# A change to a kernel

A Trainium2 kernel in raw Bass. Each change is traced through the code before it is run; then its result is given, and at the end why.

## The inputs

The reference program's inputs, by name, type and shape:

~~~text
x: float32 [32, 128, 128]
ctx_1024: float32 [32, 128, 128]
L0_attn_Wq: float32 [128, 128]
L0_attn_bq: float32 [128]
L0_attn_Wk: float32 [128, 32]
L0_attn_bk: float32 [32]
L0_attn_Wv: float32 [128, 32]
L0_attn_bv: float32 [32]
L0_attn_ln_g: float32 [128]
L0_attn_ln_b: float32 [128]
L0_attn_Wo: float32 [128, 128]
L0_attn_bo: float32 [128]
L0_xattn_w_norm: float32 [128]
L0_xattn_w_q: float32 [128, 128]
L0_xattn_b_q: float32 [128]
L0_xattn_w_kv: float32 [256, 128]
L0_xattn_b_kv: float32 [256]
L0_xattn_w_out: float32 [128, 128]
L0_xattn_b_out: float32 [128]
L0_ffn_ln1_w: float32 [128]
L0_ffn_ln2_w: float32 [128]
L0_ffn_wqkv: float32 [192, 128]
L0_ffn_wo: float32 [128, 128]
L0_ffn_gate_w: float32 [8, 128]
L0_ffn_w13: float32 [8, 512, 128]
L0_ffn_w2: float32 [8, 128, 256]
~~~

## The kernel

This version passes the check below. Parts that the changes do not touch are left out, as marked.

~~~python
from contextlib import ExitStack
import concourse.bass as bass
from concourse import mybir
P = 128
F32 = mybir.dt.float32
F32R = mybir.dt.float32r
BF16 = mybir.dt.bfloat16
U32 = mybir.dt.uint32
ALU = mybir.AluOpType
ACT = mybir.ActivationFunctionType
AX = mybir.AxisListType
HD = 8
SLOT = 32
NEG = -1e30
EPS = 1e-5
SCALE = HD ** -0.5
STREAMS = 4
KINDS = 3
STEPS = STREAMS * KINDS
SELF, CROSS, ROPE = range(KINDS)
def kind_of(n):
    return (n % STEPS) // STREAMS
def program(nc, x, ctx_in, w_self, w_crossq, w_crosskv, w_rope, w_out, bias_rows, feat_cols, tables, ident_in,
            mask_in, gate_in, w13_in, w2_in, out):
    NB = x.shape[0]
    ITER = NB // STREAMS
    E = gate_in.shape[1]
    F = w13_in.shape[1] // (2 * E)
    FC = F // P
    N = STREAMS * P
    with ExitStack() as ctx:
        def sb(name, shape, dt=F32):
            return ctx.enter_context(nc.sbuf_tensor(name, shape, dt))
        def ps(name):
            return ctx.enter_context(nc.psum_tensor(name, [P, 512], F32))
        def sem(name):
            return ctx.enter_context(nc.semaphore(name))
# ... lines 38 to 42 left out
        bias = sb("bias", [P, 832])
        b_self, b_cross = bias[:, 0:192], bias[:, 192:576]
        b_out = [bias[:, 576:704], bias[:, 704:832]]
        feat = sb("feat", [P, 5])
# ... lines 47 to 62 left out
        XL = [sb(f"XL{j}", [P, P]) for j in range(STREAMS)]
        CL = [sb(f"CL{j}", [P, P]) for j in range(STREAMS)]
        XS = [sb(f"XS{j}", [P, P]) for j in range(STREAMS)]
        H = [sb(f"H{j}", [P, P]) for j in range(STREAMS)]
        XB = [sb(f"XB{j}", [P, P]) for j in range(STREAMS)]
        xTs = sb("xTs", [P, P])
        cTs = sb("cTs", [P, P])
        T = sb("T", [P, 2 * P])
        T3 = sb("T3", [P, 5, 3, SLOT])
        rope1 = sb("rope1", [P, 20, HD])
        rope2 = sb("rope2", [P, 20, HD])
        VG = [sb(f"VG{b}", [P, 4, SLOT]) for b in range(2)]
        VC = [sb(f"VC{b}", [P, 16, SLOT]) for b in range(2)]
        Qs = [sb(f"Qs{b}", [P, 512], F32R) for b in range(2)]
        K1 = sb("K1", [P, P], F32R)
        Kz = [sb(f"Kz{b}", [P, 4, P], F32R) for b in range(2)]
        c_hi = sb("c_hi", [P, 2, P], F32R)
        c_lo = sb("c_lo", [P, 2, P], F32R)
        Qhi = [sb(f"Qhi{b}", [P, 4, P], F32R) for b in range(2)]
        Qlo = [sb(f"Qlo{b}", [P, 4, P], F32R) for b in range(2)]
        Khi = [sb(f"Khi{b}", [P, 4, P], F32R) for b in range(2)]
        Klo = [sb(f"Klo{b}", [P, 4, P], F32R) for b in range(2)]
        Mbd = [sb(f"Mbd{b}", [P, 4, P], F32R) for b in range(2)]
        negmax = sb("negmax", [P, 4, 4])
        MxG = sb("MxG", [P, 4, P])
        MxC = sb("MxC", [P, 16, HD])
        PT = [sb(f"PT{c}", [P, 512]) for c in range(4)]
        OTs = sb("OTs", [P, 512])
# ... lines 91 to 94 left out
        R = sb("R", [P, P])
# ... lines 96 to 115 left out
        lg2 = sb("lg2", [P, 4, E])
        ex = sb("ex", [P, 4, E])
        hot = sb("hot", [P, 4, E])
        hot2 = sb("hot2", [P, 4, E])
        wsum = sb("wsum", [P, 4, 1])
        wrec = sb("wrec", [P, 4, 1])
        Wr = [sb(f"Wr{b}", [P, 4, E]) for b in range(2)]
        th = [sb(f"th{b}", [P, N]) for b in range(2)]
        sg = [sb(f"sg{b}", [P, N]) for b in range(2)]
        G = [sb(f"G{b}", [P, N]) for b in range(4)]
        yw = [sb(f"yw{b}", [P, 4, P]) for b in range(2)]
        acc = [sb(f"acc{b}", [P, 4, P]) for b in range(2)]
        st_f = sb("st_f", [P, 4, 6])
        mv_f = sb("mv_f", [P, 4, 2])
        rs_f = sb("rs_f", [P, 4, 2])
        fin = [sb(f"fin{b}", [P, 4, P]) for b in range(2)]
        bA, bQ, bC, bS0, bS1, bT0, bT1, bO = [ps(f"bank{k}") for k in range(8)]
        bS, bT = [bS0, bS1], [bT0, bT1]
        w_ld = sem("w_ld")
# ... lines 135 to 141 left out
        W_ALL = 16 * 11
        per_step = {}
        def step_sem(name, *counts):
            s = sem(name)
            per_step[s] = counts if len(counts) > 1 else counts * KINDS
            return s
# ... lines 148 to 152 left out
        hi_done = step_sem("hi_done", 1)
        lo_done = step_sem("lo_done", 1)
        kz_done = step_sem("kz_done", 1)
        kz_pool = step_sem("kz_pool", 0, 1, 0)
        s_done = step_sem("s_done", 4)
        s_max = step_sem("s_max", 4)
# ... lines 159 to 161 left out
        m_evac = step_sem("m_evac", 1)
# ... lines 163 to 180 left out
        def level(s, i, n, m=None):
            counts = per_step[s]
            i, n = i + n // STEPS, n % STEPS
            if m is None:
                m = counts[kind_of(n)]
            return i * STREAMS * sum(counts) + sum(counts[kind_of(a)] for a in range(n)) + m
        def exists(i, n):
            if not isinstance(i, int):
                return True
            return 0 <= i * STEPS + n < ITER * STEPS
        def v3(ap, b):
            return ap.rearrange("p (a b) -> p a b", b=b)
        def rep(ap, k):
            return ap.unsqueeze(1).to_broadcast([ap.shape[0], k, ap.shape[1]])
        def last(ap, k):
            return ap.unsqueeze(2).to_broadcast([ap.shape[0], ap.shape[1], k])
        def thrice(ap):
            return v3(ap, SLOT).unsqueeze(2).to_broadcast([P, 5, 3, SLOT])
        block = ctx.enter_context(nc.Block())
        per_group = {}
        def p2(name, per_iter):
            s = sem(name)
            per_group[s] = per_iter
            return s
# ... lines 205 to 230 left out
        def level2(s, i, m):
            return i * per_group[s] + m
        def past(i, k):
            return not isinstance(i, int) or i > 0 or k >= 0
# ... lines 235 to 273 left out
            def store(i, b):
                sp.wait_ge(fin_done, level2(fin_done, i, 4))
                sp.sem_inc(waits_carried, 1)
                sp.dma_start(out[bass.ds(i * STREAMS, STREAMS), :, :].rearrange("b s d -> s b d"),
                             fin[b][:, :, :]).then_inc(out_done[b], 16)
# ... lines 279 to 283 left out
        def run_slots(eng, slot):
            for n in range(STEPS):
                slot(0, n)
            with eng.Fori(1, ITER) as i:
                for n in range(STEPS):
                    slot(i, n)
            for n in range(3):
                slot(ITER, n)
        def run_groups(eng, body):
            body(0, 0, True)
            body(1, 1, True)
            with eng.Fori(1, ITER // 2 - 1) as h:
                body(h * 2, 0, True)
                body(h * 2 + 1, 1, True)
            body(ITER - 2, 0, True)
            body(ITER - 1, 1, False)
        INIT_POOL = 1
        INIT_DVE = 1
        @block.tensor
        def _(pe):
            mm = nc.tensor.matmul
            def A1(i, n):
                k, j = kind_of(n), n % STREAMS
                if k == SELF:
                    pe.wait_ge(x_ld[j], 16 * (i + 1))
                else:
                    pe.wait_ge(h_done, level(h_done, i, n - STREAMS))
                if exists(i, n - 1):
                    pe.wait_ge(lo_done, level(lo_done, i, n - 1))
                src = XL[j] if k == SELF else H[j]
                t = nc.tensor.transpose(bA[:, 0:P], src[:, :], ident[:, :])
                if k == CROSS:
                    pe.wait_ge(c_ld[j], 16 * (i + 1))
                    t = nc.tensor.transpose(bA[:, 2 * P:3 * P], CL[j][:, :], ident[:, :])
                t.then_inc(xT_done, 1)
            def A2(i, n):
                k = kind_of(n)
                pe.wait_ge(xT_evac, level(xT_evac, i, n))
                if k == CROSS:
                    mm(bA[:, P:2 * P], xTs[:, :], Wcq[:, :], start=True, stop=True)
                    t = mm(bA[:, 2 * P:4 * P], cTs[:, :], Wckv[:, :], start=True, stop=True)
                else:
                    t = mm(bA[:, P:P + 192], xTs[:, :], (Wself if k == SELF else Wrope)[:, :], start=True, stop=True)
                t.then_inc(qkv_done, 1)
            def A3(i, n):
                k = kind_of(n)
                pe.wait_ge(tok, level(tok, i, n))
                if exists(i, n - 1):
                    pe.wait_ge(m_evac, level(m_evac, i, n - 1))
                if k == CROSS:
                    nc.tensor.transpose(bQ[:, 0:P], T[:, 0:P], ident[:, :])
                    t = nc.tensor.transpose(bA[:, 0:P], T[:, P:2 * P], ident[:, :])
                else:
                    for g in range(4):
                        nc.tensor.transpose(bQ[0:96, P * g:P * g + P], T3[:, g, :, :], ident[:, :])
                    t = nc.tensor.transpose(bA[0:96, 0:P], T3[:, 4, :, :], ident[:, :])
                t.then_inc(qkT_done, 1)
            def A4(i, n):
                k, b = kind_of(n), n % 2
                pe.wait_ge(kz_done, level(kz_done, i, n))
                for g in range(4):
                    if exists(i, n - 1) or g >= 2:
                        pe.wait_ge(s_max, level(s_max, i, n, g - 1))
                    if k == CROSS:
                        t = mm(bS[g % 2][:, :], Qhi[b][:, g, :], Khi[b][:, :, :], start=True, stop=True)
                    else:
                        mm(bS[g % 2][:, :], Qs[b][0:96, P * g:P * g + P], Kz[b][0:96, :, :], start=True, stop=False)
                        t = mm(bS[g % 2][:, :], ident_b[:, :], mask_b[:, :, :], start=False, stop=True)
                    t.then_inc(s_done, 1)
            def A5(i, n):
                k = kind_of(n)
                pe.wait_ge(m_done, level(m_done, i, n))
                if k == CROSS:
                    t = nc.tensor.transpose(bQ[:, 0:P], MxC[:, :, :], ident[:, :])
                else:
                    for g in range(4):
                        t = nc.tensor.transpose(v3(bQ[:, :], P)[:, g, :], MxG[:, g, :], ident[:, :])
                t.then_inc(mT_done, 1)
            def B1(i, n, cs):
                k, b = kind_of(n), n % 2
                if 0 in cs:
                    pe.wait_ge(m_evac, level(m_evac, i, n))
                    if k == CROSS:
                        pe.wait_ge(kz_pool, level(kz_pool, i, n))
                for c in cs:
                    if exists(i, n - 1) or c >= 2:
                        pe.wait_ge(exp_done, level(exp_done, i, n, c - 1))
                    o = bT[c % 2][:, :]
                    if k == CROSS:
                        mm(o, Khi[b][:, c, :], Qhi[b][:, :, :], start=True, stop=False)
                        mm(o, Khi[b][:, c, :], Qlo[b][:, :, :], start=False, stop=False)
                        mm(o, Klo[b][:, c, :], Qhi[b][:, :, :], start=False, stop=False)
                        t = mm(o, ones_r[:, c, :], Mbd[b][:, :, :], start=False, stop=True)
                    else:
                        t = mm(o, Kz[b][:, c, :], Qs[b][:, :], start=True, stop=True)
                    t.then_inc(st_done, 1)
            def B2(i, n):
                k, b = kind_of(n), n % 2
                if exists(i, n - 1):
                    pe.wait_ge(ot_evac, level(ot_evac, i, n - 1))
                for c in range(4):
                    if k == CROSS:
                        pe.wait_ge(exp_done, level(exp_done, i, n, c + 1))
                        for h in range(4):
                            t = mm(bO[SLOT * h:SLOT * h + SLOT, P * c:P * c + P], VC[b][:, 4 * c + h, :],
                                   PT[c][:, P * h:P * h + P], start=True, stop=True, tile_position=(0, SLOT * h))
                    else:
                        pe.wait_ge(causal, level(causal, i, n, c + 1))
                        t = mm(bO[SLOT * c:SLOT * c + SLOT, :], VG[b][:, c, :], PT[c][:, :], start=True, stop=True,
                               tile_position=(0, SLOT * c))
                t.then_inc(pv_done, 1)
            def C1(i, n):
                pe.wait_ge(ot_evac, level(ot_evac, i, n))
                if exists(i, n - 1):
                    pe.wait_ge(res, level(res, i, n - 1))
                for g in range(4):
                    t = nc.tensor.transpose(v3(bC[:, :], P)[:, g, :], OTs[:, P * g:P * g + P], ident[:, :])
                t.then_inc(on_done, 1)
            def C2(i, n):
                pe.wait_ge(o_ready, level(o_ready, i, n))
                t = nc.tensor.transpose(bC[:, 0:P], (On2 if kind_of(n) == SELF else On)[:, :], ident[:, :])
                t.then_inc(oT_done, 1)
            def C3(i, n):
                pe.wait_ge(oT_evac, level(oT_evac, i, n))
                mm(bC[:, P:2 * P], OnT[:, :], Wout[:, kind_of(n), :], start=True, stop=True).then_inc(y_done, 1)
            def slot(i, n):
                a, b, c = exists(i, n), exists(i, n - 1), exists(i, n - 2)
                if a:
                    A1(i, n)
                if c:
                    C1(i, n - 2)
                if b:
                    B1(i, n - 1, [0, 1])
                if a:
                    A2(i, n)
                if b:
                    B1(i, n - 1, [2, 3])
                if c:
                    C2(i, n - 2)
                if a:
                    A3(i, n)
                if b:
                    B2(i, n - 1)
                if c:
                    C3(i, n - 2)
                if a:
                    A4(i, n)
                    A5(i, n)
            pe.wait_ge(w_ld, W_ALL)
            pe.wait_ge(init_pool, INIT_POOL)
            pe.wait_ge(init_dve, INIT_DVE)
            run_slots(pe, slot)
            def pre(i):
                pe.wait_ge(pre_h, level2(pre_h, i, 4))
                for t4 in range(4):
                    t = nc.tensor.transpose(v3(bQ[:, :], P)[:, t4, :], H2[:, t4, :], ident[:, :])
                t.then_inc(pre_t, 1)
            def router(i, b):
                pe.wait_ge(pre_lo, level2(pre_lo, i, 1))
                for t4 in range(4):
                    o = bC[:, E * t4:E * t4 + E]
                    lh, ll = hT_hi[b][:, P * t4:P * t4 + P], hT_lo[b][:, P * t4:P * t4 + P]
                    mm(o, lh, gate_r[:, 0, :], start=True, stop=False)
                    mm(o, lh, gate_r[:, 1, :], start=False, stop=False)
                    t = mm(o, ll, gate_r[:, 0, :], start=False, stop=True)
                t.then_inc(pre_g, 1)
            def unit(i, b, u):
                e, f = u // FC, u % FC
                for w in range(2):
                    o = (bS if w == 0 else bT)[u % 2][:, :]
                    if w == 0:
                        if past(i, u - 2):
                            pe.wait_ge(g_done, level2(g_done, i, u - 1))
                    col = (2 * e + w) * F + f * P
                    mm(o, w13_hi[:, col:col + P], hT_hi[b][:, :], start=True, stop=False)
                    mm(o, w13_hi[:, col:col + P], hT_lo[b][:, :], start=False, stop=False)
                    t = mm(o, w13_lo[:, col:col + P], hT_hi[b][:, :], start=False, stop=True)
                t.then_inc(xu_done, 1)
            def down(i, e):
                y = (bA, bO)[e % 2]
                pe.wait_ge(g_done, level2(g_done, i, FC * (e + 1)))
                if past(i, e - 2):
                    pe.wait_ge(yw_done, level2(yw_done, i, e - 1))
                for t4 in range(4):
                    for f in range(FC):
                        t = mm(y[:, P * t4:P * t4 + P], G[(FC * e + f) % 4][:, P * t4:P * t4 + P],
                               w2_f[:, (e * FC + f) * P:(e * FC + f + 1) * P], start=(f == 0), stop=(f == FC - 1))
                t.then_inc(y2_done, 1)
            def experts(i, b, more):
                for u in range(n_units):
                    unit(i, b, u)
                    if u % FC == 0 and u >= FC:
                        down(i, u // FC - 1)
                    if more and u == 5:
                        pre(i + 1)
                    if more and u == 7:
                        router(i + 1, 1 - b)
                down(i, E - 1)
# ... lines 482 to 487 left out
        def _(act):
            def cp(out_, in_, **kw):
                return nc.scalar.activation(out_, in_, ACT.Identity if kw else ACT.Copy, **kw)
            def A1(i, n):
                k = kind_of(n)
                act.wait_ge(xT_done, level(xT_done, i, n))
                if k == SELF:
                    t = cp(xTs[:, :], bA[:, 0:P])
                elif k == CROSS:
                    cp(xTs[:, :], bA[:, 0:P], scale=norm_x)
                    t = cp(cTs[:, :], bA[:, 2 * P:3 * P])
                else:
                    t = cp(xTs[:, :], bA[:, 0:P], scale=norm_1)
                t.then_inc(xT_evac, 1)
            def A3(i, n):
                k, b = kind_of(n), n % 2
                act.wait_ge(qkT_done, level(qkT_done, i, n))
                if k == CROSS:
                    cp(c_hi[:, 0, :], bQ[:, 0:P])
                    t = cp(c_hi[:, 1, :], bA[:, 0:P])
                else:
                    cp(Qs[b][0:96, :], bQ[0:96, :])
                    t = cp(K1[0:96, :], bA[0:96, 0:P])
                t.then_inc(hi_done, 1)
            def A5(i, n):
                if kind_of(n) != CROSS:
                    act.wait_ge(mT_done, level(mT_done, i, n))
                    cp(Qs[n % 2][96:128, :], bQ[96:128, :]).then_inc(m_evac, 1)
            def B1(i, n, cs):
                for c in cs:
                    act.wait_ge(st_done, level(st_done, i, n, c + 1))
                    nc.scalar.activation(PT[c][:, :], bT[c % 2][:, :], ACT.Exp, scale=SCALE).then_inc(exp_done, 1)
            def B2(i, n):
                act.wait_ge(pv_done, level(pv_done, i, n))
                cp(OTs[:, :], bO[:, :]).then_inc(ot_evac, 1)
            def C2(i, n):
                act.wait_ge(oT_done, level(oT_done, i, n))
                kw = dict(scale=ln_g, bias=ln_b) if kind_of(n) == SELF else {}
                cp(OnT[:, :], bC[:, 0:P], **kw).then_inc(oT_evac, 1)
            def slot(i, n):
                a, b, c = exists(i, n), exists(i, n - 1), exists(i, n - 2)
                if a:
                    A1(i, n)
                if b:
                    B1(i, n - 1, [0, 1, 2, 3])
                if c:
                    C2(i, n - 2)
                if a:
                    A3(i, n)
                if b:
                    B2(i, n - 1)
                if a:
                    A5(i, n)
            act.wait_ge(w_ld, W_ALL)
            run_slots(act, slot)
            act.wait_ge(w13_ld, 32)
            half = E * F
            for q in range(2):
                cp(w13_hi[:, half * q:half * q + half], w13_f[:, half * q:half * q + half]).then_inc(init_act, 1)
            def pre(i, b):
                act.wait_ge(pre_t, level2(pre_t, i, 1))
                cp(hT_hi[b][:, :], bQ[:, :], scale=norm_2).then_inc(pre_hi, 1)
            def route(i):
                act.wait_ge(rt, level2(rt, i, 10))
                nc.scalar.activation(ex[:, :, :], lg2[:, :, :], ACT.Exp).then_inc(rt_exp, 1)
            def experts(i, b, more):
                for u in range(n_units):
                    act.wait_ge(xu_done, level2(xu_done, i, u + 1))
                    if past(i, u - 2):
                        act.wait_ge(sg_done, level2(sg_done, i, u - 1))
                    nc.scalar.activation(th[u % 2][:, :], bS[u % 2][:, :], ACT.Tanh, scale=0.5).then_inc(tanh_done, 1)
                    if more and u == 5:
                        pre(i + 1, 1 - b)
                    if more and u == 9:
                        route(i + 1)
            pre(0, 0)
            route(0)
            run_groups(act, experts)
        @block.vector
        def _(dve):
            V = nc.vector
            def A2(i, n):
                k, b = kind_of(n), n % 2
                dve.wait_ge(qkv_done, level(qkv_done, i, n))
                if k == SELF:
                    V.tensor_tensor(T3[:, :, :, :], thrice(bA[:, P:P + 160]), thrice(b_self[:, 0:160]), ALU.add)
                    t = V.tensor_tensor(VG[b][:, :, 0:HD], v3(bA[:, P + 160:P + 192], HD), v3(b_self[:, 160:192], HD), ALU.add)
                    t.then_inc(tok, 1)
                elif k == CROSS:
                    V.tensor_tensor(T[:, :], bA[:, P:3 * P], b_cross[:, 0:2 * P], ALU.add)
                    t = V.tensor_tensor(VC[b][:, :, 0:HD], v3(bA[:, 3 * P:4 * P], HD), v3(b_cross[:, 2 * P:3 * P], HD), ALU.add)
                    t.then_inc(tok, 1)
                else:
                    src = v3(bA[:, P:P + 160], HD)
                    h = HD // 2
                    V.tensor_tensor(rope1[:, :, :], src, rep(cos_t, 20), ALU.mult).then_inc(tok, 1)
                    V.tensor_tensor(rope2[:, :, 0:h], src[:, :, h:HD], rep(sin_t[:, 0:h], 20), ALU.mult).then_inc(tok, 1)
                    t = V.tensor_tensor(rope2[:, :, h:HD], src[:, :, 0:h], rep(sin_t[:, h:HD], 20), ALU.mult)
                    V.tensor_copy(VG[b][:, :, 0:HD], v3(bA[:, P + 160:P + 192], HD))
                    t.then_inc(tok, 1)
                    dve.wait_ge(tok, level(tok, i, n, 3))
                    V.tensor_tensor(T3[:, :, :, :], thrice(rope1[:, :, :].rearrange("p a b -> p (a b)")),
                                        thrice(rope2[:, :, :].rearrange("p a b -> p (a b)")), ALU.add).then_inc(tok, 1)
            def A3(i, n):
                k, b = kind_of(n), n % 2
                dve.wait_ge(hi_done, level(hi_done, i, n))
                if k == CROSS:
                    V.tensor_tensor(c_lo[:, 0, :], bQ[:, 0:P], c_hi[:, 0, :].bitcast(F32), ALU.subtract)
                    t = V.tensor_tensor(c_lo[:, 1, :], bA[:, 0:P], c_hi[:, 1, :].bitcast(F32), ALU.subtract)
                    t.then_inc(lo_done, 1)
                    V.tensor_tensor(Qhi[b][:, :, :], rep(c_hi[:, 0, :].bitcast(F32), 4), last(same_c, P), ALU.mult)
                    t = V.tensor_tensor(Khi[b][:, :, :], rep(c_hi[:, 1, :].bitcast(F32), 4), last(same_r, P), ALU.mult)
                    t.then_inc(kz_done, 1)
                else:
                    V.tensor_tensor(Qs[b][32:64, :], bQ[32:64, :], Qs[b][32:64, :].bitcast(F32), ALU.subtract)
                    t = V.tensor_tensor(K1[64:96, :], bA[64:96, 0:P], K1[64:96, :].bitcast(F32), ALU.subtract)
                    t.then_inc(lo_done, 1)
                    dve.wait_ge(lo_done, level(lo_done, i, n))
                    t = V.tensor_tensor(Kz[b][0:96, :, :], rep(K1[0:96, :].bitcast(F32), 4), last(same_c[0:96, :], P), ALU.mult)
                    t.then_inc(kz_done, 1)
            def A4(i, n):
                k = kind_of(n)
                for g in range(4):
                    dve.wait_ge(s_done, level(s_done, i, n, g + 1))
                    dst = negmax[:, g, :] if k != CROSS else negmax[:, :, g]
                    V.tensor_reduce(dst, v3(bS[g % 2][:, :], P), AX.X, ALU.max, negate=True).then_inc(s_max, 1)
                dve.wait_ge(s_max, level(s_max, i, n))
                src = negmax[:, :, :]
                if k == CROSS:
                    flat = src.rearrange("p a b -> p (a b)")
                    hi, lo = MxC[:, :, 0], MxC[:, :, 1]
                else:
                    flat = src
                    mv = MxG[:, :, 96:128].rearrange("p g (c d) -> p g c d", d=HD)
                    hi, lo = mv[:, :, :, 0], mv[:, :, :, 1]
                V.tensor_copy(hi.bitcast(F32R), flat).then_inc(m_hi, 1)
                dve.wait_ge(m_hi, level(m_hi, i, n))
                V.tensor_tensor(lo, flat, hi, ALU.subtract).then_inc(m_done, 1)
            def A5(i, n):
                if kind_of(n) == CROSS:
                    dve.wait_ge(mT_done, level(mT_done, i, n))
                    V.tensor_tensor(Mbd[n % 2][:, :, :], rep(bQ[:, 0:P], 4), last(same_c, P), ALU.mult).then_inc(m_evac, 1)
            def C1(i, n):
                k = kind_of(n)
                dve.wait_ge(on_done, level(on_done, i, n))
                ov = bC[:, :].rearrange("p (g c d) -> p g c d", c=4, d=SLOT)
                V.reciprocal(rec[:, :, :], ov[:, :, :, HD]).then_inc(c_dve, 1)
                dve.wait_ge(c_dve, level(c_dve, i, n, 1))
                dst = On[:, :].rearrange("p (g c d) -> p g c d", c=4, d=HD)
                r4 = rec[:, :, :].unsqueeze(3).to_broadcast([P, 4, 4, HD])
                t = V.tensor_tensor(dst, ov[:, :, :, 0:HD], r4, ALU.mult)
                if k != SELF:
                    t.then_inc(o_ready, 1)
                    return
                t.then_inc(c_dve, 1)
                dve.wait_ge(c_dve, level(c_dve, i, n, 2))
                V.bn_stats(st_in[:, :], On[:, :]).then_inc(c_dve, 1)
                dve.wait_ge(c_dve, level(c_dve, i, n, 3))
                dve.sem_inc(waits_carried, 1)
                V.bn_aggr(mv_in[:, :], st_in[:, :]).then_inc(c_dve, 1)
            def C1b(i, n):
                if kind_of(n) == SELF:
                    dve.wait_ge(ln_in, level(ln_in, i, n))
                    V.tensor_scalar(On2[:, :], On[:, :], mv_in[:, 0:1], rs_in[:, 1:2], ALU.subtract, ALU.mult).then_inc(o_ready, 1)
            def C3(i, n):
                k, j = kind_of(n), n % STREAMS
                dve.wait_ge(y_done, level(y_done, i, n))
                if k == ROPE:
                    t = V.tensor_tensor(X3[:, bass.ds(((i + n // STEPS) * STREAMS + j) * P, P)], bC[:, P:2 * P], XS[j][:, :], ALU.add)
                    t.then_inc(res, 1)
                    return
                dve.wait_ge(xb_done, level(xb_done, i, n))
                V.tensor_tensor(R[:, :], bC[:, P:2 * P], XB[j][:, :], ALU.add).then_inc(res, 1)
                dve.wait_ge(res, level(res, i, n))
                V.bn_stats(st_post[:, :], R[:, :]).then_inc(post, 1)
                dve.wait_ge(post, level(post, i, n, 1))
                dve.sem_inc(waits_carried, 1)
                V.bn_aggr(mv_post[:, :], st_post[:, :]).then_inc(post, 1)
            def D(i, n):
                k, j = kind_of(n), n % STREAMS
                if k == ROPE:
                    return
                dve.wait_ge(ln_post, level(ln_post, i, n, 2))
                V.tensor_scalar(XS[j][:, :], R[:, :], mv_post[:, 0:1], rs_post[:, 1:2], ALU.subtract, ALU.mult).then_inc(xs_done, 1)
                dve.wait_ge(xs_done, level(xs_done, i, n))
                dve.wait_ge(ln_post, level(ln_post, i, n))
                V.tensor_scalar(H[j][:, :], XS[j][:, :], rs_post[:, 5:6], None, ALU.mult).then_inc(h_done, 1)
            def slot(i, n):
                a, c, d = exists(i, n), exists(i, n - 2), exists(i, n - 3)
                if d:
                    D(i, n - 3)
                if c:
                    C1(i, n - 2)
                if a:
                    A2(i, n)
                if c:
                    C1b(i, n - 2)
                if a:
                    A3(i, n)
                if a:
                    A4(i, n)
                if c:
                    C3(i, n - 2)
                if a:
                    A5(i, n)
            dve.wait_ge(w_ld, W_ALL)
            dve.wait_ge(init_pool, INIT_POOL)
            V.tensor_copy(ident_b[:, :], ident[:, :])
            V.tensor_copy(mask_b[:, :, :], rep(mask_f[:, :], 4))
            for b in range(2):
                V.tensor_tensor(Kz[b][96:128, :, :], rep(ones_f[96:128, :], 4), last(slot3_one[96:128, :], P), ALU.mult)
            V.tensor_tensor(ones_r[:, :, :], rep(ones_f[:, :], 4), last(cross_one, P), ALU.mult)
            V.tensor_copy(gate_r[:, 0, :], gate_f[:, :]).then_inc(init_dve, 1)
            dve.wait_ge(init_dve, 1)
# ... lines 702 to 708 left out
            def x3(i, t4):
                return X3[:, bass.ds((i * STREAMS + t4) * P, P)]
# ... lines 711 to 723 left out
            def pre2(i, b):
                dve.wait_ge(pre_hi, level2(pre_hi, i, 1))
                V.scalar_tensor_tensor(hT_lo[b][:, :], bQ[:, :], norm_2, hT_hi[b][:, :].bitcast(F32), ALU.mult,
                                       ALU.subtract).then_inc(pre_lo, 1)
            def route1(i):
                dve.wait_ge(pre_g, level2(pre_g, i, 1))
                V.tensor_copy(lg[:, :, :], v3(bC[:, 0:4 * E], E)).then_inc(rt, 1)
                dve.wait_ge(rt, level2(rt, i, 1))
                dve.sem_inc(waits_carried, 1)
# ... lines 733 to 740 left out
            def route2(i, b):
# ... lines 742 to 747 left out
                dve.wait_ge(rt, level2(rt, i, 13))
                V.tensor_tensor(hot[:, :, :], hot[:, :, :], hot2[:, :, :], ALU.add).then_inc(rt, 1)
                dve.wait_ge(rt_exp, level2(rt_exp, i, 1))
                dve.wait_ge(rt, level2(rt, i, 14))
                V.tensor_tensor(hot2[:, :, :], hot[:, :, :], ex[:, :, :], ALU.mult).then_inc(rt, 1)
                dve.wait_ge(rt, level2(rt, i, 15))
                V.tensor_reduce(wsum[:, :, 0], hot2[:, :, :], AX.X, ALU.add).then_inc(rt, 1)
                dve.wait_ge(rt, level2(rt, i, 16))
                V.reciprocal(wrec[:, :, :], wsum[:, :, :]).then_inc(rt, 1)
# ... lines 757 to 759 left out
            def weigh(i, b, e):
                dve.wait_ge(y2_done, level2(y2_done, i, e + 1))
                if past(i, e - 2):
                    dve.wait_ge(acc_done, level2(acc_done, i, e - 1))
                y = (bA, bO)[e % 2]
                V.tensor_tensor(yw[e % 2][:, :, :], v3(y[:, :], P), Wr[b][:, :, e:e + 1].to_broadcast([P, 4, P]),
                                ALU.mult).then_inc(yw_done, 1)
            def final1(i, b):
                dve.wait_ge(acc_done, level2(acc_done, i, E))
                for t4 in range(4):
                    V.bn_stats(st_f[:, t4, :], acc[b][:, t4, :]).then_inc(fin_st, 1)
                for t4 in range(4):
                    dve.wait_ge(fin_st, level2(fin_st, i, t4 + 1))
                    dve.sem_inc(waits_carried, 1)
                    t = V.bn_aggr(mv_f[:, t4, :], st_f[:, t4, :])
                t.then_inc(fin_st, 1)
            def final2(i, b):
                dve.wait_ge(fin_rs, level2(fin_rs, i, 2))
                if not (isinstance(i, int) and i < 2):
                    dve.wait_ge(out_done[b], 8 * (i - b))
                for t4 in range(4):
                    V.tensor_scalar(fin[b][:, t4, :], acc[b][:, t4, :], mv_f[:, t4, 0:1], rs_f[:, t4, 1:2], ALU.subtract,
                                    ALU.mult).then_inc(fin_done, 1)
# ... lines 783 to 817 left out
        def _(pool):
            G_ = nc.gpsimd
            def xb(i, n):
                k, j = kind_of(n), n % STREAMS
                if k == ROPE:
                    return
                if k == SELF:
                    pool.wait_ge(x_ld[j], 16 * (i + 1))
                    if exists(i, n - STREAMS):
                        pool.wait_ge(res, level(res, i, n - STREAMS))
                else:
                    pool.wait_ge(xs_done, level(xs_done, i, n - STREAMS))
                src = XL[j] if k == SELF else XS[j]
                G_.tensor_tensor(XB[j][:, :], src[:, :], b_out[k], ALU.add).then_inc(xb_done, 1)
            def kz(i, n):
                b = n % 2
                if kind_of(n) == CROSS:
                    pool.wait_ge(lo_done, level(lo_done, i, n))
                    G_.tensor_tensor(Qlo[b][:, :, :], rep(c_lo[:, 0, :].bitcast(F32), 4), last(same_c, P), ALU.mult)
                    G_.tensor_tensor(Klo[b][:, :, :], rep(c_lo[:, 1, :].bitcast(F32), 4), last(same_r, P), ALU.mult).then_inc(kz_pool, 1)
            def sel(i, n, cs):
                if kind_of(n) == CROSS:
                    return
                for c in cs:
                    pool.wait_ge(exp_done, level(exp_done, i, n, c + 1))
                    pool.sem_inc(waits_carried, 1)
                    G_.affine_select(out=v3(PT[c][:, :], P), in_=v3(PT[c][:, :], P), pattern=[[0, 4], [1, P]],
                                         compare_op=ALU.is_ge, fill=0.0, base=0, channel_multiplier=-1).then_inc(causal, 1)
            def rs_inner(i, n):
                if kind_of(n) != SELF:
                    return
                pool.wait_ge(c_dve, level(c_dve, i, n))
                G_.tensor_tensor(rs_in[:, 0:1], mv_in[:, 1:2], eps_col, ALU.add).then_inc(ln_in, 1)
                pool.wait_ge(ln_in, level(ln_in, i, n, 1))
                G_.tensor_tensor(rs_in[:, 1:2], rs_in[:, 0:1], minus_half, ALU.pow).then_inc(ln_in, 1)
            def rs_after(i, n):
                if kind_of(n) == ROPE:
                    pool.wait_ge(res, level(res, i, n))
                    col = bass.ds(((i + n // STEPS) * STREAMS + n % STREAMS) * P, P)
                    G_.tensor_tensor(X23[:, col], X3[:, col], XS[n % STREAMS][:, :], ALU.add).then_inc(xb_done, 1)
                    return
                pool.wait_ge(post, level(post, i, n))
                G_.tensor_tensor(rs_post[:, 0:1], mv_post[:, 1:2], eps_col, ALU.add).then_inc(ln_post, 1)
                pool.wait_ge(ln_post, level(ln_post, i, n, 1))
                G_.tensor_tensor(rs_post[:, 1:2], rs_post[:, 0:1], minus_half, ALU.pow).then_inc(ln_post, 1)
                pool.wait_ge(ln_post, level(ln_post, i, n, 2))
                G_.tensor_tensor(rs_post[:, 2:3], rs_post[:, 1:2], mv_post[:, 1:2], ALU.mult).then_inc(ln_post, 1)
                pool.wait_ge(ln_post, level(ln_post, i, n, 3))
                G_.tensor_tensor(rs_post[:, 3:4], rs_post[:, 1:2], rs_post[:, 2:3], ALU.mult).then_inc(ln_post, 1)
                pool.wait_ge(ln_post, level(ln_post, i, n, 4))
                G_.tensor_tensor(rs_post[:, 4:5], rs_post[:, 3:4], eps_col, ALU.add).then_inc(ln_post, 1)
                pool.wait_ge(ln_post, level(ln_post, i, n, 5))
                G_.tensor_tensor(rs_post[:, 5:6], rs_post[:, 4:5], minus_half, ALU.pow).then_inc(ln_post, 1)
            def slot(i, n):
                a, b, c = exists(i, n), exists(i, n - 1), exists(i, n - 2)
                if a:
                    xb(i, n)
                if c:
                    rs_inner(i, n - 2)
                if b:
                    sel(i, n - 1, [0, 1, 2, 3])
                if a:
                    kz(i, n)
                if c:
                    rs_after(i, n - 2)
            G_.memset(MxG[:, :, :], 0.0)
            G_.memset(MxC[:, :, :], 0.0)
            G_.memset(ones_f[:, :], 1.0)
            for b in range(2):
                G_.memset(VG[b][:, :, :], 0.0)
                G_.memset(VC[b][:, :, :], 0.0)
            pool_set = G_.memset(rs_in[:, :], 0.0)
            pool_set.then_inc(pool_zero, 1)
            pool.wait_ge(pool_zero, 1)
            for b in range(2):
                G_.memset(VG[b][:, :, HD:HD + 1], 1.0)
                t = G_.memset(VC[b][:, :, HD:HD + 1], 1.0)
            t.then_inc(init_pool, 1)
            pool.wait_ge(w_ld, W_ALL)
            run_slots(pool, slot)
            def pre(i):
                pool.wait_ge(pre_q, level2(pre_q, i, 1))
                G_.tensor_tensor(q4[:, :, 1:2], q4[:, :, 0:1], mv4[:, :, 1:2], ALU.add).then_inc(pre_pool, 1)
                pool.wait_ge(pre_pool, level2(pre_pool, i, 1))
                G_.tensor_tensor(q4[:, :, 0:1], q4[:, :, 1:2], rep(eps_col, 4), ALU.add).then_inc(pre_pool, 1)
                pool.wait_ge(pre_pool, level2(pre_pool, i, 2))
                G_.tensor_tensor(rs4[:, :, :], q4[:, :, 0:1], rep(minus_half, 4), ALU.pow).then_inc(pre_rs, 1)
            def accumulate(i, b, e):
                pool.wait_ge(yw_done, level2(yw_done, i, e + 1))
                if e == 0:
                    if not (isinstance(i, int) and i < 2):
                        pool.wait_ge(fin_done, level2(fin_done, i - 2, 4))
                    src = v3(X23[:, bass.ds(i * N, N)], P)
                else:
                    pool.wait_ge(acc_done, level2(acc_done, i, e))
                    src = acc[b][:, :, :]
                G_.tensor_tensor(acc[b][:, :, :], src, yw[e % 2][:, :, :], ALU.add).then_inc(acc_done, 1)
            def final(i):
                pool.wait_ge(fin_st, level2(fin_st, i, 5))
                G_.tensor_tensor(rs_f[:, :, 0:1], mv_f[:, :, 1:2], rep(eps_col, 4), ALU.add).then_inc(fin_rs, 1)
                pool.wait_ge(fin_rs, level2(fin_rs, i, 1))
                G_.tensor_tensor(rs_f[:, :, 1:2], rs_f[:, :, 0:1], rep(minus_half, 4), ALU.pow).then_inc(fin_rs, 1)
            def experts(i, b, more):
                first = isinstance(i, int) and i == 0
                if not first:
                    final(i - 1)
                if more:
                    pre(i + 1)
                for e in range(E):
                    accumulate(i, b, e)
# ... lines 928 to 931 left out
def kernel(**inputs):
# ... lines 933 to 936 left out
    C = np.ascontiguousarray
    f = np.float32
    T = 128
    def q_order(w):
        return w.reshape(4, 4, 8, -1).transpose(1, 0, 2, 3).reshape(128, -1)
# ... lines 942 to 955 left out
    tables = np.concatenate([same_c, same_r, cos, cos, -sin, sin, same_c & two, same_r & two,
                             np.tile(np.arange(8), (128, 1)), np.full((128, 1), -0.5), np.full((128, 1), EPS)], axis=1).astype(f)
    mask = np.where(p[None, :] > p[:, None], f(NEG), f(0)).astype(f)
    E = a["L0_ffn_gate_w"].shape[0]
# ... lines 960 to 978 left out
    aps = [nc.dram_tensor(k, v.shape, mybir.dt.from_np(v.dtype), kind="ExternalInput").ap() for k, v in arrays.items()]
    out = nc.dram_tensor("out", a["x"].shape, F32, kind="ExternalOutput").ap()
# ... lines 981 to 984 left out
~~~

## The check

Each version is built for the chip and then run in the instruction-level simulator with its race detector on. The run must end, and the outputs must be finite and agree with the reference within bounds. A version can fail by a data race, a semaphore race, a deadlock, NaN or inf, wrong values, a read of memory that it has not written, or a refusal by the build. The simulator fills memory that was never written with NaN and refuses most reads of bytes that still belong to an earlier tile.

## Change 1, to the kernel above

~~~diff
--- before.py
+++ after.py
@@ -71,8 +71,8 @@
         T3 = sb("T3", [P, 5, 3, SLOT])
         rope1 = sb("rope1", [P, 20, HD])
         rope2 = sb("rope2", [P, 20, HD])
-        VG = [sb(f"VG{b}", [P, 4, SLOT]) for b in range(2)]
-        VC = [sb(f"VC{b}", [P, 16, SLOT]) for b in range(2)]
+        VG = [sb(f"VG{b}", [P, 4, SLOT]) for b in range(3)]
+        VC = [sb(f"VC{b}", [P, 16, SLOT]) for b in range(3)]
         Qs = [sb(f"Qs{b}", [P, 512], F32R) for b in range(2)]
         K1 = sb("K1", [P, P], F32R)
         Kz = [sb(f"Kz{b}", [P, 4, P], F32R) for b in range(2)]
@@ -122,7 +122,7 @@
         Wr = [sb(f"Wr{b}", [P, 4, E]) for b in range(2)]
         th = [sb(f"th{b}", [P, N]) for b in range(2)]
         sg = [sb(f"sg{b}", [P, N]) for b in range(2)]
-        G = [sb(f"G{b}", [P, N]) for b in range(4)]
+        G = PT
         yw = [sb(f"yw{b}", [P, 4, P]) for b in range(2)]
         acc = [sb(f"acc{b}", [P, 4, P]) for b in range(2)]
         st_f = sb("st_f", [P, 4, 6])
@@ -328,8 +328,8 @@
             def A3(i, n):
                 k = kind_of(n)
                 pe.wait_ge(tok, level(tok, i, n))
-                if exists(i, n - 1):
-                    pe.wait_ge(m_evac, level(m_evac, i, n - 1))
+                if exists(i, n - 2):
+                    pe.wait_ge(m_evac, level(m_evac, i, n - 2))
                 if k == CROSS:
                     nc.tensor.transpose(bQ[:, 0:P], T[:, 0:P], ident[:, :])
                     t = nc.tensor.transpose(bA[:, 0:P], T[:, P:2 * P], ident[:, :])
@@ -338,10 +338,11 @@
                         nc.tensor.transpose(bQ[0:96, P * g:P * g + P], T3[:, g, :, :], ident[:, :])
                     t = nc.tensor.transpose(bA[0:96, 0:P], T3[:, 4, :, :], ident[:, :])
                 t.then_inc(qkT_done, 1)
-            def A4(i, n):
+            def A4(i, n, gs):
                 k, b = kind_of(n), n % 2
-                pe.wait_ge(kz_done, level(kz_done, i, n))
-                for g in range(4):
+                if 0 in gs:
+                    pe.wait_ge(kz_done, level(kz_done, i, n))
+                for g in gs:
                     if exists(i, n - 1) or g >= 2:
                         pe.wait_ge(s_max, level(s_max, i, n, g - 1))
                     if k == CROSS:
@@ -353,6 +354,8 @@
             def A5(i, n):
                 k = kind_of(n)
                 pe.wait_ge(m_done, level(m_done, i, n))
+                if exists(i, n + 1):
+                    pe.wait_ge(lo_done, level(lo_done, i, n + 1))
                 if k == CROSS:
                     t = nc.tensor.transpose(bQ[:, 0:P], MxC[:, :, :], ident[:, :])
                 else:
@@ -385,11 +388,11 @@
                     if k == CROSS:
                         pe.wait_ge(exp_done, level(exp_done, i, n, c + 1))
                         for h in range(4):
-                            t = mm(bO[SLOT * h:SLOT * h + SLOT, P * c:P * c + P], VC[b][:, 4 * c + h, :],
+                            t = mm(bO[SLOT * h:SLOT * h + SLOT, P * c:P * c + P], VC[n % 3][:, 4 * c + h, :],
                                    PT[c][:, P * h:P * h + P], start=True, stop=True, tile_position=(0, SLOT * h))
                     else:
                         pe.wait_ge(causal, level(causal, i, n, c + 1))
-                        t = mm(bO[SLOT * c:SLOT * c + SLOT, :], VG[b][:, c, :], PT[c][:, :], start=True, stop=True,
+                        t = mm(bO[SLOT * c:SLOT * c + SLOT, :], VG[n % 3][:, c, :], PT[c][:, :], start=True, stop=True,
                                tile_position=(0, SLOT * c))
                 t.then_inc(pv_done, 1)
             def C1(i, n):
@@ -411,24 +414,30 @@
                 if a:
                     A1(i, n)
                 if c:
+                    B1(i, n - 2, [2])
+                if b:
+                    A4(i, n - 1, [2])
+                if a:
+                    A2(i, n)
+                if c:
+                    B1(i, n - 2, [3])
+                if b:
+                    A4(i, n - 1, [3])
+                if a:
+                    A3(i, n)
+                if c:
+                    B2(i, n - 2)
+                if b:
+                    A5(i, n - 1)
+                if c:
                     C1(i, n - 2)
+                if a:
+                    A4(i, n, [0, 1])
                 if b:
                     B1(i, n - 1, [0, 1])
-                if a:
-                    A2(i, n)
-                if b:
-                    B1(i, n - 1, [2, 3])
                 if c:
                     C2(i, n - 2)
-                if a:
-                    A3(i, n)
-                if b:
-                    B2(i, n - 1)
-                if c:
                     C3(i, n - 2)
-                if a:
-                    A4(i, n)
-                    A5(i, n)
             pe.wait_ge(w_ld, W_ALL)
             pe.wait_ge(init_pool, INIT_POOL)
             pe.wait_ge(init_dve, INIT_DVE)
@@ -528,16 +537,17 @@
                 a, b, c = exists(i, n), exists(i, n - 1), exists(i, n - 2)
                 if a:
                     A1(i, n)
-                if b:
-                    B1(i, n - 1, [0, 1, 2, 3])
-                if c:
-                    C2(i, n - 2)
+                if c:
+                    B1(i, n - 2, [2, 3])
                 if a:
                     A3(i, n)
+                if c:
+                    B2(i, n - 2)
                 if b:
-                    B2(i, n - 1)
-                if a:
-                    A5(i, n)
+                    A5(i, n - 1)
+                    B1(i, n - 1, [0, 1])
+                if c:
+                    C2(i, n - 2)
             act.wait_ge(w_ld, W_ALL)
             run_slots(act, slot)
             act.wait_ge(w13_ld, 32)
@@ -571,11 +581,11 @@
                 dve.wait_ge(qkv_done, level(qkv_done, i, n))
                 if k == SELF:
                     V.tensor_tensor(T3[:, :, :, :], thrice(bA[:, P:P + 160]), thrice(b_self[:, 0:160]), ALU.add)
-                    t = V.tensor_tensor(VG[b][:, :, 0:HD], v3(bA[:, P + 160:P + 192], HD), v3(b_self[:, 160:192], HD), ALU.add)
+                    t = V.tensor_tensor(VG[n % 3][:, :, 0:HD], v3(bA[:, P + 160:P + 192], HD), v3(b_self[:, 160:192], HD), ALU.add)
                     t.then_inc(tok, 1)
                 elif k == CROSS:
                     V.tensor_tensor(T[:, :], bA[:, P:3 * P], b_cross[:, 0:2 * P], ALU.add)
-                    t = V.tensor_tensor(VC[b][:, :, 0:HD], v3(bA[:, 3 * P:4 * P], HD), v3(b_cross[:, 2 * P:3 * P], HD), ALU.add)
+                    t = V.tensor_tensor(VC[n % 3][:, :, 0:HD], v3(bA[:, 3 * P:4 * P], HD), v3(b_cross[:, 2 * P:3 * P], HD), ALU.add)
                     t.then_inc(tok, 1)
                 else:
                     src = v3(bA[:, P:P + 160], HD)
@@ -583,7 +593,7 @@
                     V.tensor_tensor(rope1[:, :, :], src, rep(cos_t, 20), ALU.mult).then_inc(tok, 1)
                     V.tensor_tensor(rope2[:, :, 0:h], src[:, :, h:HD], rep(sin_t[:, 0:h], 20), ALU.mult).then_inc(tok, 1)
                     t = V.tensor_tensor(rope2[:, :, h:HD], src[:, :, 0:h], rep(sin_t[:, h:HD], 20), ALU.mult)
-                    V.tensor_copy(VG[b][:, :, 0:HD], v3(bA[:, P + 160:P + 192], HD))
+                    V.tensor_copy(VG[n % 3][:, :, 0:HD], v3(bA[:, P + 160:P + 192], HD))
                     t.then_inc(tok, 1)
                     dve.wait_ge(tok, level(tok, i, n, 3))
                     V.tensor_tensor(T3[:, :, :, :], thrice(rope1[:, :, :].rearrange("p a b -> p (a b)")),
@@ -592,6 +602,8 @@
                 k, b = kind_of(n), n % 2
                 dve.wait_ge(hi_done, level(hi_done, i, n))
                 if k == CROSS:
+                    if kind_of(n - 1) == CROSS:
+                        dve.wait_ge(kz_pool, level(kz_pool, i, n - 1))
                     V.tensor_tensor(c_lo[:, 0, :], bQ[:, 0:P], c_hi[:, 0, :].bitcast(F32), ALU.subtract)
                     t = V.tensor_tensor(c_lo[:, 1, :], bA[:, 0:P], c_hi[:, 1, :].bitcast(F32), ALU.subtract)
                     t.then_inc(lo_done, 1)
@@ -605,12 +617,14 @@
                     dve.wait_ge(lo_done, level(lo_done, i, n))
                     t = V.tensor_tensor(Kz[b][0:96, :, :], rep(K1[0:96, :].bitcast(F32), 4), last(same_c[0:96, :], P), ALU.mult)
                     t.then_inc(kz_done, 1)
-            def A4(i, n):
+            def A4(i, n, gs):
                 k = kind_of(n)
-                for g in range(4):
+                for g in gs:
                     dve.wait_ge(s_done, level(s_done, i, n, g + 1))
                     dst = negmax[:, g, :] if k != CROSS else negmax[:, :, g]
                     V.tensor_reduce(dst, v3(bS[g % 2][:, :], P), AX.X, ALU.max, negate=True).then_inc(s_max, 1)
+            def M(i, n):
+                k = kind_of(n)
                 dve.wait_ge(s_max, level(s_max, i, n))
                 src = negmax[:, :, :]
                 if k == CROSS:
@@ -673,23 +687,27 @@
                 dve.wait_ge(ln_post, level(ln_post, i, n))
                 V.tensor_scalar(H[j][:, :], XS[j][:, :], rs_post[:, 5:6], None, ALU.mult).then_inc(h_done, 1)
             def slot(i, n):
-                a, c, d = exists(i, n), exists(i, n - 2), exists(i, n - 3)
+                a, b, c, d = exists(i, n), exists(i, n - 1), exists(i, n - 2), exists(i, n - 3)
+                if b:
+                    A4(i, n - 1, [2])
+                if a:
+                    A2(i, n)
+                if b:
+                    A4(i, n - 1, [3])
+                    M(i, n - 1)
+                if a:
+                    A3(i, n)
                 if d:
                     D(i, n - 3)
+                if b:
+                    A5(i, n - 1)
                 if c:
                     C1(i, n - 2)
                 if a:
-                    A2(i, n)
+                    A4(i, n, [0, 1])
                 if c:
                     C1b(i, n - 2)
-                if a:
-                    A3(i, n)
-                if a:
-                    A4(i, n)
-                if c:
                     C3(i, n - 2)
-                if a:
-                    A5(i, n)
             dve.wait_ge(w_ld, W_ALL)
             dve.wait_ge(init_pool, INIT_POOL)
             V.tensor_copy(ident_b[:, :], ident[:, :])
@@ -869,27 +887,28 @@
                 pool.wait_ge(ln_post, level(ln_post, i, n, 5))
                 G_.tensor_tensor(rs_post[:, 5:6], rs_post[:, 4:5], minus_half, ALU.pow).then_inc(ln_post, 1)
             def slot(i, n):
-                a, b, c = exists(i, n), exists(i, n - 1), exists(i, n - 2)
+                a, b, c, d = exists(i, n), exists(i, n - 1), exists(i, n - 2), exists(i, n - 3)
+                if d:
+                    rs_after(i, n - 3)
+                if c:
+                    sel(i, n - 2, [2, 3])
                 if a:
                     xb(i, n)
+                    kz(i, n)
+                if b:
+                    sel(i, n - 1, [0, 1])
                 if c:
                     rs_inner(i, n - 2)
-                if b:
-                    sel(i, n - 1, [0, 1, 2, 3])
-                if a:
-                    kz(i, n)
-                if c:
-                    rs_after(i, n - 2)
             G_.memset(MxG[:, :, :], 0.0)
             G_.memset(MxC[:, :, :], 0.0)
             G_.memset(ones_f[:, :], 1.0)
-            for b in range(2):
+            for b in range(3):
                 G_.memset(VG[b][:, :, :], 0.0)
                 G_.memset(VC[b][:, :, :], 0.0)
             pool_set = G_.memset(rs_in[:, :], 0.0)
             pool_set.then_inc(pool_zero, 1)
             pool.wait_ge(pool_zero, 1)
-            for b in range(2):
+            for b in range(3):
                 G_.memset(VG[b][:, :, HD:HD + 1], 1.0)
                 t = G_.memset(VC[b][:, :, HD:HD + 1], 1.0)
             t.then_inc(init_pool, 1)
~~~

### Trace

**Step 1, the hunks in order.**
- VG and VC grow from two buffers to three.
- `G = PT`: four buffers of the second phase alias the attention probabilities.
- PE A3 waits `m_evac` of n-2 instead of n-1 (bQ).
- PE A4 takes groups `gs` (bS, s_max, s_done).
- PE A5 gains a wait on `lo_done` of n+1 (bQ).
- B2 indexes `VG[n % 3]` and `VC[n % 3]`.
- The PE slot is reordered: B1 and A4 are split over two slots, and A5 and B2 each move one slot later.
- ACT slot is reordered the same way.
- DVE A2 writes `[n % 3]`. A3 gains a `kz_pool` wait (c_lo). A4 is split and M is new. The slot is reordered.
- Pool slot: rs_after is at n-3, sel is split, and the memsets run over three buffers.

**Step 2, VG and VC.** In slot n DVE A2(n) writes `VG[n % 3]` after `qkv_done`. The old reader is B2(n-3), in PE slot n-1, ahead of A2(n) on PE. The Trainium skill's TensorE page has matmuls complete in program order, so `qkv_done(n)` covers that read. B2(n-2) runs after A2(n), on another residue. STEPS is 12, a multiple of 3, so n = -1 gives buffer 2, and so does 11. Both memset loops reach `range(3)`, and `init_pool` sits on the last memset. Every buffer therefore has zeros and its ones column.

**Step 3, G = PT.** Both are four F32 tiles of 512 columns. Could a G write meet a late PT read? G is made from `tanh_done`, which follows `xu_done` from `unit`, issued after all of `run_slots` on PE, the last B2 included. B2 itself waited for `exp_done` or `causal`. The G writing lines are left out, but a gated product cannot be formed before its matmul. Space shrinks.

**Step 4, bQ.** PE slot n is A3(n), B2(n-2), A5(n-1). A3(n) overwrites the maxima of A5(n-2), whose evacuation is awaited by `m_evac, level(m_evac, i, n - 2)`. A5(n-1) overwrites the Q transposes of n. Their readers are ACT A3(n), then DVE A3(n) after `hi_done`, and `lo_done` is incremented on DVE's last read. `pe.wait_ge(lo_done, level(lo_done, i, n + 1))` closes it. In the tail, A5(ITER,-1) has `exists(ITER, 0)` false and there is no next A3.

Can `m_evac`, raised by ACT and DVE, be met by the wrong increment? Increment n-1 needs A5(n-1), which follows A3(n), which waited for n-2. At n=2, A3 waits for step 0 before A5(1). The increments stay in order.

**Step 5, bA.** A1(n) waits `lo_done(n-1)`, the last read of bA by step n-1. A3(n) writes bA after `tok(n)`. For ROPE the fourth tok follows the VG copy on DVE. That closes.

**Step 6, A4 split.** s_done runs n-1:[2], n-1:[3], n:[0,1], so it is monotone. A4(n,0) waits the third s_max of n-1, freeing bS0; A4(n,1) waits the fourth. DVE follows the same order. Could negmax be overwritten by A4(n,[0]) before M(n-1) reads it? PE A5(n-1) waits `m_done(n-1)` before A4(n), so the reduction's `s_done` follows both reads. MxG and MxC are rewritten by M(n) after `s_done(n,4)` in slot n+1, after A5(n-1).

**Step 7, Q and K buffers.** Step n writes parity n%2, last read by B1(n-2,[3]). That matmul precedes A3(n) on PE, so `qkT_done(n)` covers it for ACT, then DVE through `hi_done` and Pool through `lo_done`. Qs rows 96:128 are written later still. c_hi and K1 are single: A4(n-1) waited `kz_done(n-1)` before A3(n).

c_lo lost its old path through B1, so is the added wait enough? For n=5..7 it waits `kz_pool(n-1)`. For n=4 the previous CROSS is nine steps back, and its B1 waited `kz_pool`. Pool kz(n-1) needs only `lo_done(n-1)` and earlier work, so no cycle.

**Step 8, PT and bT.** ACT slot n: B1(n-2,[2,3]), A3(n), B2(n-2), A5(n-1), B1(n-1,[0,1]). PT[0] and PT[1] are rewritten only after `pv_done(n-2)`. PT[2] and PT[3] are rewritten in slot n after B2(n-3) in slot n-1. B1(n-1,0) waits three exponentials of n-2, and c=1 waits four. Pool's sel keeps causal in order: [2,3] of n-2, then [0,1] of n-1. PE waits causal c+1 before each non-CROSS product.

**Step 9, xb_done.** Both xb and the ROPE branch of rs_after raise it. Old slots gave xb(n), ra(n-2), xb(n+1). New ones give xb(n), then ra(n-2) at the head of slot n+1, then xb(n+1). The sequence is identical, so counts mean what they did. C3(13) meets the fourteenth increment at ra(11) in Pool slot 14, before DVE slot 15, if ROPE counts one; that count is left out, but the order is unchanged.

**Step 10, statistics.** Pool rs_after(n-3) writes rs_post; D(n-3) reads it in slot n. The next rs_after(n-2) waits `post(n-2)`, from DVE C3(n-2) after D(n-3). C3(n-2) rewrites R and mv_post after D waited full ln_post. XS of ROPE 8 is read by ra(8) in slot 11 and rewritten by D(12) after ra(12). On, OnT, OTs and bC keep their guards: C1(n-2) waits `res(n-3)` from the prior slot.

**Step 11, deadlock.** In slot n, PE A1 needs D(n-4), in DVE slot n-1, which needs Pool's rs_after(n-4) at the head of slot n-1 and C3(n-4) in slot n-2. A2 needs ACT A1. A3 needs DVE A2, ahead of DVE's A4 [3]. A5(n-1) needs M, ACT A3(n) and DVE A3(n), all ahead of their own waits on A5. B2(n-2) needs sel(n-2,[2,3]), early in Pool's slot. B1(n-1,[0,1]) needs A5's evacuation. C2(n-2) needs rs_inner, which follows sel(n-1,[0,1]), fed by the B1 before C2. C1b follows DVE A4(n,[0,1]), whose matmuls precede. No cycle is found.

**Step 12, ends.** At ITER, n=0..2 runs the last A4, B1, B2, C3, and at n=2 D and rs_after of n=-1. Slot 0 skips all negatives. Loads are partly left out; XL and CL readers only keep their order behind the same semaphores.

**Step 13, forecast.** No fault was found. The riskiest new access is A5(n-1) writing bQ over the transposes of n, closed by the `lo_done` wait; next is c_lo, closed by `kz_pool`. The version should pass, with residual doubt in the left-out load and gating lines.

Verdict before the run: it passes the check (chance of passing: 90 in 100).

### Result

The version passed the check.

## Why change 1 passed

A near version failed with a data race:

~~~text
RaceCondition: Single-core race (core 0)
WRITE(c_lo) without proper synchronization with prior op READ(c_lo) which is Pool instruction #81, but this WRITE is only synchronized with Pool instructions through #79.
Prior Instruction I-7170 :  PL TensorTensor wait:S[lo_done]>=7 out=[dt.float32r@Qlo0_set:[[512, 128], [1, 512]]] in=[dt.float32@c_lo_set:[[256, 128], [0, 4], [1, 128]], dt.float32@tab_set:[[42, 128], [1, 4], [0, 128]]] op=AluOpType.mult 
Current Instruction I-4678 : DVE TensorTensor wait:S[hi_done]>=8 out=[dt.float32r@c_lo_set:[[256, 128], [1, 128]]] in=[dt.float32@bank1_set:[[512, 128], [1, 128]], dt.float32@c_hi_set:[[256, 128], [1, 128]]] op=AluOpType.subtract 
~~~

From that version to this one:

~~~diff
--- before.py
+++ after.py
@@ -603,4 +603,6 @@
                 dve.wait_ge(hi_done, level(hi_done, i, n))
                 if k == CROSS:
+                    if kind_of(n - 1) == CROSS:
+                        dve.wait_ge(kz_pool, level(kz_pool, i, n - 1))
                     V.tensor_tensor(c_lo[:, 0, :], bQ[:, 0:P], c_hi[:, 0, :].bitcast(F32), ALU.subtract)
                     t = V.tensor_tensor(c_lo[:, 1, :], bA[:, 0:P], c_hi[:, 1, :].bitcast(F32), ALU.subtract)
~~~

The weakest place is the single buffer `c_lo`. DVE A3(n) rewrites it while Pool `kz(n - 1)` may still read it into `Qlo` and `Klo`. In the kernel before the change, PE slot n ran B1(n-1,[0,1]), with its `kz_pool` wait, ahead of A3(n). That order reached DVE through `qkT_done` and `hi_done`. The change puts B1(n-1,[0,1]) after A3(n), so that path is gone. The rule, from the code and the message: the overwrite needs a wait reached only after the Pool read completes.

`dve.wait_ge(kz_pool, level(kz_pool, i, n - 1))` supplies it. Without that line the message names the pair: Pool I-7170, `lo_done`>=7, is step 6; DVE I-4678, `hi_done`>=8, is step 7.

Step 7 is the uncovered one. In slots 4 and 5, C1b waits `ln_in` from `rs_inner`, which now follows `kz` on Pool, so steps 5 and 6 are covered. In slot 6, C1b does nothing, and D(3) reaches only `rs_after` of step 3, ahead of `kz(6)`; that is likely the message's #79. For n=4 the previous CROSS is nine steps back, and its B1 had waited. The near version on a chip was not run.

The trace in hindsight. Step 7 decided it: "c_lo lost its old path through B1", followed by the added wait for n=5..7, the nine steps back for n=4, and a check that the wait adds no cycle. The near version's race confirms that the line is needed. The pass settles, for the simulator, the doubts left in steps 3, 9 and 12 about the gating lines, the `xb_done` count and the loads, which rested partly on left-out lines.

To carry over. When a software pipeline is reordered across engines, look for each single buffer whose overwrite was ordered only through another engine's wait, and check that the wait still comes before the signal that releases the overwrite, for every step kind.
